# A change to a kernel

A Trainium2 kernel in raw Bass. Each change is traced through the code before it is run; then its result is given, and at the end why.

## The kernel

This version passes the check below. Parts that the changes do not touch are left out, as marked.

~~~python
from contextlib import ExitStack
import numpy as np
import concourse.bass as bass
from concourse import mybir
F32 = mybir.dt.float32
BF16 = mybir.dt.bfloat16
F32R = mybir.dt.float32r
U32 = mybir.dt.uint32
ALU = mybir.AluOpType
ACT = mybir.ActivationFunctionType
AX = mybir.AxisListType
P = 128
B = 32
# ... lines 14 to 21 left out
NG = B // 4
# ... lines 23 to 29 left out
NX = 4
N = B * S
CAP = N // NX
COLS = 2 * B + NG
FLAT = 3 * B
UNIT = 9
ROWS = 256
CT = (N + NX * (ROWS - 1)) // ROWS
UT = (N - CAP + NX * (ROWS - 1)) // ROWS
FIXED = -(-N // ROWS)
DEPTH = 4
TILES = -(-(CT + UT) // DEPTH) * DEPTH
RN = CT * ROWS
# ... lines 43 to 49 left out
EARLY = -(-(N - N // NG - NX * (ROWS - 1)) // ROWS)
NOWHERE = 2.0 ** 14
AWAY = 2.0 ** 17
KTH = CT
CONSTS = dict(valid=COLS, ids=COLS, away=COLS, seg=NX * COLS, seg9=NX * UNIT, seg96=NX * FLAT, quarter=4, rank=NX, base=2 * NX,
              kth=KTH, tile=TILES, rows=TILES, lane=1, one=2 * NX)
CWIDTH = sum(CONSTS.values())
# ... lines 57 to 81 left out
class Routed:
    def __init__(self, sb):
# ... lines 84 to 88 left out
        self.before = sb("before", [P, P])
        self.ones = sb("ones", [P, P])
        self.ident = sb("ident", [P, P])
        self.by_token = sb("by_token", [P, COLS, NE])
        self.OH = sb("OH", [P, 2, NX, COLS])
        self.key = sb("key", [P, NX, COLS])
        self.pmax = sb("pmax", [P, COLS, 2])
        self.meta = sb("meta", [P, 2, COLS, 2])
        self.pos = sb("pos", [P, 2, COLS], U32)
# ... lines 98 to 102 left out
        self.first = sb("first", [P, 2 * NX])
        self.used = sb("used", [P, 2 * NX + 1])
        self.past = sb("past", [P, EARLY, NX - 1])
        self.tex = sb("tex", [P, EARLY])
        self.wrow = sb("wrow", [P, TILES], U32)
        self.lrow = sb("lrow", [P, TILES], U32)
def count_tiles(dve, K, done, ne):
    C, bc = K.c, lambda x, shape: x.broadcast_to(shape)
    done(dve.tensor_tensor(K.more[:, 0:ne, :], bc(K.counts[:, 0:ne].rearrange("p (e a) -> p e a", a=1), [P, ne, KTH]),
                           bc(C["kth"].rearrange("p (a k) -> p a k", a=1), [P, ne, KTH]), ALU.is_gt))
    done(dve.tensor_reduce(K.nt[:, 0:ne], K.more[:, 0:ne, :], AX.X, ALU.add))
def place_tiles(dve, K, done, ne, lo, hi, past, moved, tex, start):
    C, bc = K.c, lambda x, shape: x.broadcast_to(shape)
    m, nj = hi - lo, ne - 1
    at = slice(lo - start, hi - start)
    tile = bc(C["tile"][:, at].rearrange("p (t a) -> p t a", a=1), [P, m, nj])
    each = lambda x: bc(x.rearrange("p (a e) -> p a e", a=1), [P, m, nj])
    done(dve.tensor_tensor(past, tile, each(K.first[:, 0:nj]), ALU.is_ge))
    done(dve.tensor_reduce(tex, past, AX.X, ALU.add))
    done(dve.tensor_scalar(K.wrow[:, lo:hi], tex, float(P), C["lane"], ALU.mult, ALU.add))
    done(dve.tensor_tensor(moved, past, each(K.skip[:, 0:nj]), ALU.mult))
    done(dve.tensor_reduce(tex, moved, AX.X, ALU.add))
    if start:
        done(dve.scalar_tensor_tensor(tex, bc(K.used[:, 0:1], [P, m]), float(ROWS), tex, ALU.mult, ALU.add))
    done(dve.tensor_tensor(K.lrow[:, lo:hi], tex, C["rows"][:, at], ALU.add))
# ... lines 128 to 133 left out
def attention(nc, A, K, rows_d, sorted_d, list_d, out):
    ctx = ExitStack()
    with ctx:
        def sb(name, shape, dt=F32):
            return ctx.enter_context(nc.sbuf_tensor(name, shape, dt))
        def ps(name, shape, dt=F32):
            return ctx.enter_context(nc.psum_tensor(name, shape, dt))
        def sem(name):
            return ctx.enter_context(nc.semaphore(name))
        def sems(name, n):
            return [sem(f"{name}{i}") for i in range(n)]
        ident, by_token, C = K.ident, K.by_token, K.c
# ... lines 146 to 205 left out
        first_in, consts_in = sem("first_in"), sem("consts_in")
        base_set, late_set = sem("base_set"), sem("late_set")
        consts_set = sem("consts_set")
        zeroed, vt_zeroed = sem("zeroed"), sem("vt_zeroed")
# ... lines 210 to 214 left out
        r_filled, r_emptied = sem("r_filled"), sem("r_emptied")
        steps = sem("steps")
# ... lines 217 to 219 left out
        xn_ready, xnt_ready = sem("xn_ready"), sem("xnt_ready")
        rr_ready, rrt_ready = sem("rr_ready"), sem("rrt_ready")
        tails_copied = sem("tails_copied")
        nmax_ready = sem("nmax_ready")
        mrow_in = sems("mrow_in", 2)
        exps, masked = sem("exps"), sem("masked")
        usbt_copied = sem("usbt_copied")
        xn2_ready, xn2t_ready = sem("xn2_ready"), sem("xn2t_ready")
        rows_out = sems("rows_out", 2)
        tails_out = sem("tails_out")
        nobody_set, padded = sem("nobody_set"), sem("padded")
        z_ready, e_ready, oh_ready, pos_ready = sem("z_ready"), sem("e_ready"), sem("oh_ready"), sem("pos_ready")
        listed = sem("listed")
        staged, ready, sorted_out = sems("staged", 2), sem("stage_ready"), sems("sorted_out", 2)
        stage_set = sem("stage_set")
        first = ((w_emb, "w_emb"), (base, "base"), (biasb, "biasb"), (ident, "ident"))
        loads = ((w_qkv, "w_qkv"), (cosw, "cosw"), (sinw, "sinw"), (masks, "masks"), (tmask_f, "tmask"), (w_o, "w_o"), (w_r, "w_r"),
                 (K.consts, "rconsts"), (K.before, "before"))
# ... lines 238 to 254 left out
        def staged_by(n):
            return sum(16 * (GROUP if m % GROUP < GROUP - 1 else GROUP + 3) for m in range(n % 2, n + 1, 2))
        @block.sync
        def _(sp):
# ... lines 259 to 284 left out
            for t in map(Turn, range(TURNS)):
# ... lines 286 to 288 left out
                if t.t == 0:
                    load_x(0)
                    for dst, src in first:
# ... lines 292 to 353 left out
        def _(pe):
            pe.wait_ge(first_in, 16 * len(first))
# ... lines 356 to 458 left out
            def rank(u):
# ... lines 460 to 462 left out
                pe.matmul(g[:, 0:n], K.before[:], mine, start=True, stop=True)
# ... lines 464 to 571 left out
        def _(act):
            act = nc.scalar
            act.wait_ge(consts_set, n_set)
            def take(use, i):
                act.wait_ge(g_filled[bank(use, i)], nth(use, i))
                return G[bank(use, i)]
            def emptied(use, i, ins):
                ins.then_inc(g_emptied[bank(use, i)], 1)
            def copy_tokens(use, i, dst, tiles):
                g = take(use, i)
                emptied(use, i, act.activation(dst[0:KC, :, :], g[0:KC, 0:2 * tiles * P].rearrange("p (c t) -> p c t", c=2), ACT.Copy))
            def copy_values(use, i, k):
                g = take(use, i)
# ... lines 585 to 588 left out
            def attended(b, j):
                g = take(f"PV{j}", b)
                emptied(f"PV{j}", b, act.activation(Usb[b % 2][:, j, :], g[:, 0:S], ACT.Copy))
            def copy_heads(b, c):
                g = take(f"KQ{c}", b)
                emptied(f"KQ{c}", b, act.activation(QKT[b % 3][:, 2 * c:2 * c + 2, 0:2 * P],
                                                    g[:].rearrange("p (j t) -> p j t", j=2), ACT.Copy))
            for t in map(Turn, range(TURNS)):
# ... lines 597 to 610 left out
                if t.tail[1] is not None:
# ... lines 612 to 614 left out
                    for use, lo, n in (("KQt0", 0, 4), ("KQt1", 4, 2)):
                        src = take(use, g)
# ... lines 617 to 645 left out
                if t.mid is not None:
                    if t.mid:
                        act.wait_ge(mrow_in[(t.mid - 1) % 2], 112 * ((t.mid - 1) // 2 + 1))
                    g = take("MT", t.mid)
# ... lines 650 to 652 left out
                if t.tail[0] is not None:
                    g = t.tail[0]
                    src = take("Vt", g)
# ... lines 656 to 662 left out
        def _(pool):
# ... lines 664 to 692 left out
            for t in map(Turn, range(TURNS)):
# ... lines 694 to 738 left out
                if n is not None:
# ... lines 740 to 749 left out
                    pool.tensor_copy(stage[:].bitcast(U32)[:, half, :, RC + 1], C["ids"][:, cs]).then_inc(ready, 1)
# ... lines 751 to 758 left out
        def _(dve):
# ... lines 760 to 769 left out
            dve.wait_ge(first_in, 16 * len(first))
# ... lines 771 to 776 left out
            for kind in range(2):
                dve.tensor_copy(K.meta[:, kind, :, 1], C["ids"]).then_inc(late_set, 1)
            dve.tensor_copy(K.cnt[:], C["base"][:, 0:NX]).then_inc(base_set, 1)
            made = 0
            def done(ins):
                nonlocal made
                made += 1
                ins.then_inc(steps, 1)
                return made
# ... lines 786 to 792 left out
            def take(use, i):
                dve.wait_ge(g_filled[bank(use, i)], nth(use, i))
                return G[bank(use, i)]
# ... lines 796 to 810 left out
            def scale(which, k, dst, src):
                return dve.tensor_scalar(dst, src, mv[:, which, k, 0:1], rstd[:, which, k:k + 1], ALU.subtract, ALU.mult)
            def scale_twice(which, k, dst, src):
                scale(which, k, dst[:, 0:P], src[:, 0:P])
                twice = lambda x: x.rearrange("p (a d) -> p a d", d=D - P)
                return scale(which, k, twice(dst[:, P:DX]), twice(src[:, P:D]).broadcast_to([P, 2, D - P]))
# ... lines 817 to 824 left out
            def rotate(use, i, k, a, b):
                g = take(use, i)
                pair = lambda x: x.rearrange("p (m two) -> p m two", two=2)
                dve.tensor_tensor(a, g[:, 0:2 * D], cosw[:, k, :], ALU.mult)
                emptied(use, i, dve.tensor_tensor(pair(b), pair(g[:, 0:2 * D])[:, :, ::-1], pair(sinw[:, k, :]), ALU.mult))
            def divide(use, i, k, dst):
                g = take(use, i)
# ... lines 832 to 834 left out
                emptied(use, i, dve.tensor_tensor(dst.rearrange("p (h d) -> p h d", d=HD), heads[:, :, 0:HD],
                                                  rec[:, k, :].rearrange("p (h a) -> p h a", a=1).broadcast_to([P, HEADS, HD]), ALU.mult))
            bc = lambda x, shape: x.broadcast_to(shape)
# ... lines 838 to 841 left out
            order = bc(C["rank"].rearrange("p (a b e) -> p a b e", a=1, b=1), [P, UNIT, 2, NX])
# ... lines 843 to 848 left out
            def choose(u):
# ... lines 850 to 853 left out
                then(dve.tensor_tensor(ez[:], ez[:], per_choice(mx[:]), ALU.mult))
                then(dve.tensor_reduce(pmax, ez[:], AX.X, ALU.max))
                then(dve.tensor_tensor(z[:], ez[:], per_choice(pmax), ALU.is_equal))
                then(dve.tensor_tensor(z[:], z[:], order, ALU.mult))
                then(dve.tensor_reduce(total[:], z[:], AX.X, ALU.max))
                for kind in range(2):
                    ins = dve.tensor_tensor(OH[:, kind, :, cols(u)].rearrange("p e c -> p c e"),
                                            bc(total[:, :, kind:kind + 1], [P, UNIT, NX]), order[:, :, 0, :], ALU.is_equal)
                then(ins)
                valid = bc(C["valid"][:, cols(u)].rearrange("p (a c) -> p a c", a=1), per_unit)
                dve.tensor_tensor(OH[:, 1, :, cols(u)], OH[:, 1, :, cols(u)], valid, ALU.mult)
                dve.tensor_tensor(OH[:, 0, :, cols(u)], OH[:, 0, :, cols(u)], valid, ALU.mult).then_inc(oh_ready, 1)
            def position(u):
# ... lines 867 to 869 left out
                dve.tensor_tensor(K.key[:, :, cols(u)], mine, bc(pmax[:, :, 0].rearrange("p (a c) -> p a c", a=1), per_unit), ALU.mult)
                then(dve.reciprocal(mx[:], pmax))
                dve.tensor_tensor(K.meta[:, :, cols(u), 0].rearrange("p s c -> p c s"), pmax, mx[:], ALU.mult)
                g = take("RK", u)
                then(dve.tensor_tensor_scan(flat(run_[:]), C["seg9"], g[:, n:2 * n], 0.0, ALU.mult, ALU.add))
# ... lines 875 to 878 left out
                then(dve.tensor_tensor(rk[:], rk[:], mine, ALU.mult))
                then(dve.tensor_tensor(K.cnt[:], K.cnt[:], run_[:, :, UNIT - 1], ALU.add))
                then(dve.tensor_reduce(posf[:], rk[:].rearrange("p e c -> p c e"), AX.X, ALU.add))
                dve.tensor_tensor(K.pos[:, 0, cols(u)], posf[:], C["away"][:, cols(u)], ALU.add).then_inc(pos_ready, 1)
            def early_tiles():
                then(dve.tensor_tensor(K.counts[:, 0:NX], K.cnt[:], C["base"][:, 0:NX], ALU.subtract))
                then(dve.tensor_scalar(K.counts[:, 0:NX], K.counts[:, 0:NX], float(1 - ROWS), None, ALU.add))
                count_tiles(dve, K, then, NX)
                dve.tensor_scalar(K.skip[:, 0:NX], K.nt[:, 0:NX], -float(ROWS), float(RN), ALU.mult, ALU.add)
                dve.memset(K.used[:], 0.0)
                then(dve.tensor_tensor_scan(K.first[:, 0:NX], C["one"][:, 0:NX], K.nt[:, 0:NX], 0.0, ALU.mult, ALU.add))
                place_tiles(dve, K, then, NX, 0, EARLY, K.past[:], K.past[:], K.tex[:], 0)
                then(dve.tensor_scalar(K.first[:, 0:NX], K.first[:, 0:NX], float(EARLY), None, ALU.min))
                dve.tensor_copy(K.used[:, 0:1], K.first[:, 0:1])
                then(dve.tensor_tensor(K.used[:, 1:NX], K.first[:, 1:NX], K.first[:, 0:NX - 1], ALU.subtract))
            for t in map(Turn, range(TURNS)):
                if t.t == 0:
                    aggr(LN1T, 1, norm_tail(0))
                if t.end is not None:
                    b = t.end
                    g = take("WO", b)
                    x = h[b % 8][:].rearrange("p t d -> p (t d)")
                    emptied("WO", b, dve.tensor_tensor(x, g[:, 0:2 * D], x, ALU.add))
                if t.tail[9] is not None:
                    g = take("WOt", t.tail[9])
# ... lines 904 to 916 left out
                if t.new is not None:
# ... lines 918 to 920 left out
                    g = take("E0", b)
# ... lines 922 to 932 left out
                if t.new is not None:
                    b = t.new
                    g = take("E1", b)
# ... lines 936 to 981 left out
                if t.tail[10] is not None:
                    g = take("RTt", t.tail[10])
# ... lines 984 to 988 left out
                if t.end is not None:
                    g = take("RT", t.end)
# ... lines 991 to 1003 left out
                    if g:
                        dve.wait_ge(rrt_ready, g)
                    rotate("QKt", g, 2, ropeAt[:], ropeBt[:])
                g = (t.t + 1) // 4
                if t.t % 4 == 3 and g < NG:
                    aggr(LN1T, 1, norm_tail(g))
                    scale_tail(g)
class Tile:
    def __init__(self, quad, i, since=None):
        self.since = since
        self.quad, self.i, self.n, self.par = quad, i, quad * DEPTH + i, i % 2
        self.number = self.n if isinstance(quad, int) else None
        self.opens = self.number == 0 or self.number is None and i == 0
        self.closes = i == DEPTH - 1 and (self.number is None or self.number == STATIC - 1)
    def before(self, k):
        return Tile(self.quad, self.i - k) if self.i >= k else Tile(self.quad - 1, self.i - k + DEPTH)
    def next(self):
        return Tile(self.quad + (self.i + 1) // DEPTH, (self.i + 1) % DEPTH)
    def at_least(self, n):
        return self.number is None or self.number >= n
    def sorted(self):
        return self.number is not None and self.number < EARLY
    def gathers(self):
        return (self.quad - len(range(self.i, EARLY, DEPTH))) * 32 + 32
    def lists(self):
        return (self.quad - len(range(self.i, EARLY, DEPTH))) * 16 + 16
    def based(self):
        return self.at_least(FIXED)
# ... lines 1032 to 1043 stand in the diff
    last, since = load_last(eng)
    with eng.Fori(STATIC // DEPTH, TILES // DEPTH) as quad:
        with eng.If(quad < last + 1):
            for i in range(DEPTH):
                body(Tile(quad, i))
        with eng.Else():
            eng.nop()
    finish(Tile(last, DEPTH - 1, since))
def experts(nc, A, K, rows_d, sorted_d, list_d, out):
    ctx = ExitStack()
    with ctx:
        def sb(name, shape, dt=F32):
            return ctx.enter_context(nc.sbuf_tensor(name, shape, dt))
        def ps(name):
            return ctx.enter_context(nc.psum_tensor(name, [P, 512], F32))
        def sem(name):
            return ctx.enter_context(nc.semaphore(name))
        def sems(name, n=DEPTH):
            return [sem(f"{name}{i}") for i in range(n)]
        C, eye, OH, key = K.c, K.ident, K.OH, K.key
        T = sb("T", [P, NX])
        cand = sb("cand", [P, NX])
        step = sb("step", [P, 1])
        gain = sb("gain", [P, NX])
        part = sb("part", [P, NX])
        need = sb("need", [P, NX])
        flag = sb("flag", [P, NX, COLS])
        tie = sb("tie", [P, NX, COLS])
        tie96 = sb("tie96", [P, NX, FLAT])
        run96 = sb("run96", [P, NX, FLAT])
        rk96 = sb("rk96", [P, NX, FLAT])
        mine96 = sb("mine96", [P, NX, NG, 4])
        run_ = sb("run", [P, NX, COLS])
        rk = sb("rk", [P, NX, COLS])
        posf = sb("posf", [P, COLS])
        drop = sb("drop", [P, COLS])
        wrow, lrow, counts, first = K.wrow, K.lrow, K.counts, K.first
        past = sb("late_past", [P, TILES - EARLY, 2 * NX - 1])
        moved = sb("late_moved", [P, TILES - EARLY, 2 * NX - 1])
        tex = sb("late_tex", [P, TILES - EARLY])
# ... lines 1084 to 1089 stand in the diff
        W = [sb(f"W{i}", [P, WCOLS]) for i in range(DEPTH)]
        X = [sb(f"X{i}", [P, 2, RW]) for i in range(DEPTH)]
        base = [sb(f"base_rows{i}", [P, 2, D]) for i in range(DEPTH)]
        XH = [sb(f"XH{i}", [P, 2 * ROWS], F32R) for i in range(2)]
        XL = [sb(f"XL{i}", [P, ROWS], F32R) for i in range(2)]
        Wh = [sb(f"Wh{i}", [P, 2 * FF], F32R) for i in range(2)]
        Wl = [sb(f"Wl{i}", [P, 2 * FF], F32R) for i in range(2)]
        Gl = [sb(f"Gl{i}", [P, FC, ROWS]) for i in range(2)]
        Yb = sb("Yb", [P, 2, D])
        Y = [sb(f"Y{i}", [P, 2, D]) for i in range(DEPTH)]
        xt_ps, in_col, of_col = (ps(f"{x}_ps") for x in ("xt", "in_col", "of_col"))
        y_ps = [ps(f"y_ps{i}") for i in range(2)]
        h_ps = [ps(f"h_ps{i}") for i in range(3)]
        cnt_ps = in_col[:, 448:448 + NX]
# ... lines 1104 to 1110 stand in the diff
        w_in, w2_in = sems("w_in"), sems("w2_in")
        gid_ready, sid_ready = sem("gid_ready"), sem("sid_ready")
        x_in, sorted_in = sems("rows_in"), sems("sorted_in")
        base_in = sems("base_in")
        xt_filled, xh_ready, xt_ready = sem("xt_filled"), sem("xh_ready"), sem("xt_ready")
        wh_ready, wl_ready = sem("wh_ready"), sem("wl_ready")
        h_filled, g_ready = sem("h_filled"), sem("g_ready")
        y_filled, yb_ready, y_ready = sem("y_filled"), sem("yb_ready"), sem("y_ready")
        y_out = sems("y_out")
        apart = {e: sem(f"apart_{i}") for i, e in enumerate((nc.sync.engine, nc.gpsimd.engine))}
        def wait_apart(eng, semaphore, value):
            eng.wait_ge(semaphore, value)
            if not isinstance(value, int):
                eng.sem_inc(apart[eng.engine], 1)
        block = ctx.enter_context(nc.Block())
        out_rows = out.rearrange("b s d -> (b s) d")
        all_rows = rows_d.rearrange("b s d -> (b s) d")
        def load_last(eng):
            if eng is not nc.vector:
                eng.wait_ge(placed, 2)
            last = eng.value_load(last_quad[0:1, 0:1], min_val=STATIC // DEPTH - 1, max_val=TILES // DEPTH - 1)
            if eng is not nc.vector:
                return last, None
            first = len(range(DEPTH - 1, FIXED, DEPTH))
            return last, eng.value_load(last_quad[0:1, 1:2], min_val=STATIC // DEPTH - 1 - first, max_val=TILES // DEPTH - 1 - first)
        def halves(w, half):
            return w[:, 0:2 * FF].rearrange("p (c h f) -> p c h f", c=2, h=2)[:, :, half, :]
        @block.sync
        def _(sp):
            def load_w(t):
                row = sp.value_load(wrow[0:1, bass.ds(t.n, 1)], min_val=0, max_val=(2 * NX - 1) * P)
# ... lines 1142 to 1145 left out
            def load_sorted(t):
                if t.number >= DEPTH:
                    sp.wait_ge(sid_ready, t.n - (DEPTH - 1))
                row = sp.value_load(lrow[0:1, bass.ds(t.n, 1)], min_val=0, max_val=NX * RN - ROWS)
                sp.dma_start(X[t.i][:], sorted_d[bass.ds(row, ROWS), :].rearrange("(p k) c -> p k c", k=2)).then_inc(sorted_in[t.i], 16)
            def load_list(t):
                if t.at_least(EARLY + DEPTH):
                    wait_apart(sp, list_in[t.i], t.lists() - 16)
                row = sp.value_load(lrow[0:1, bass.ds(t.n, 1)], min_val=0, max_val=2 * NX * RN - ROWS)
                sp.dma_start(L[:, bass.ds(t.n * 4, 4)], list_d[bass.ds(row, ROWS), :].rearrange("(p k) c -> p (k c)", k=2)).then_inc(list_in[t.i], 16)
            def body(t):
                if t.number == 0:
                    for i in range(DEPTH):
                        load_w(Tile(0, i))
                if t.at_least(DEPTH):
                    if t.number == EARLY:
                        sp.wait_ge(placed, 1)
                        sp.wait_ge(listed, 16 * UNIT)
                    if t.number == FIXED:
                        sp.wait_ge(placed, 2)
                        sp.wait_ge(spread_out, 16 * COLS)
# ... lines 1167 to 1172 left out
        def _(pool):
            for c in range(COLS - UNIT, COLS):
                send_ids(pool, K, list_d, 0, c, listed)
            for x in base:
                pool.memset(x[:], 0.0).then_inc(cleared, 1)
            pool.wait_ge(cleared, DEPTH)
            pool.sem_inc(gid_ready, EARLY)
            def list_ids(t):
                return L[:, bass.ds(t.n * 4, 4)].rearrange("p (k c) -> p k c", c=2)[:, :, 1]
            def pick(t):
                wait_apart(pool, list_in[t.i], t.lists())
                if t.at_least(EARLY + 2):
                    wait_apart(pool, x_in[(t.i - 2) % DEPTH], t.before(2).gathers())
                pool.tensor_copy(gid[t.par][:], list_ids(t)).then_inc(gid_ready, 1)
            def gather(t):
                if t.number is None:
                    pick(t)
                wait_apart(pool, y_ready, t.n - (DEPTH - 1))
                if t.number is not None and t.number < EARLY + DEPTH:
                    pool.wait_ge(sid_ready, t.n - (DEPTH - 1))
                wait_apart(pool, gid_ready, t.n + 1)
                for k in range(2):
                    pool.indirect_dma_start(X[t.i][:, k, 0:RC], None, all_rows, bass.IndirectOffsetOnAxis(gid[t.par][:, k:k + 1], 0),
                                            bounds_check=N - 1, oob_is_err=False).then_inc(x_in[t.i], 16)
            def number(t):
                if t.at_least(DEPTH):
                    wait_apart(pool, y_out[t.i], t.quad * 32)
                if t.sorted():
                    pool.wait_ge(sorted_in[t.i], t.quad * 16 + 16)
                ids = X[t.i][:].bitcast(U32)[:, :, RC + 1] if t.sorted() else list_ids(t)
# ... lines 1203 to 1210 stand in the diff
                    pool.indirect_dma_start(base[t.i][:, k, :], None, out_rows, bass.IndirectOffsetOnAxis(sid[t.i][:, k:k + 1], 0),
                                            bounds_check=N - 1, oob_is_err=False).then_inc(base_in[t.i], 16)
            def send(t):
                wait_apart(pool, y_ready, t.n + 1)
                if not t.based():
                    wait_apart(pool, sid_ready, t.n + 1)
                for k in range(2):
                    pool.indirect_dma_start(out_rows, bass.IndirectOffsetOnAxis(sid[t.i][:, k:k + 1], 0), Y[t.i][:, k, :],
                                            None, bounds_check=N - 1, oob_is_err=False).then_inc(y_out[t.i], 16)
            def body(t):
                if not t.sorted():
                    gather(t)
                if t.number is None:
                    fetch(t.before(1))
                    send(t.before(2))
                elif t.n >= 3:
                    send(t.before(3))
                    if t.n >= FIXED + 2:
                        fetch(t.before(2))
                if t.number is not None and t.number < STATIC - 1:
                    if t.number >= EARLY - 1:
# ... lines 1232 to 1240 stand in the diff
                    send(t.before(2))
                    fetch(t.before(1))
            def finish(t):
                fetch(t)
                send(t.before(1))
                send(t)
                for e in y_out:
                    wait_apart(pool, e, t.quad * 32 + 32)
            tiles(pool, body, load_last, finish)
        @block.tensor
        def _(pe):
            def turn(t):
                if t.sorted():
                    pe.wait_ge(sorted_in[t.i], t.quad * 16 + 16)
                else:
                    pe.wait_ge(x_in[t.i], t.gathers())
                if t.at_least(1):
                    pe.wait_ge(xt_ready, t.n)
                for k in range(2):
                    pe.transpose(xt_ps[:, k * P:(k + 1) * P], X[t.i][:, k, 0:P], eye[:])
                    mm = pe.transpose(xt_ps[:, ROWS + k * P:ROWS + (k + 1) * P],
                                      X[t.i][:, k, P:DX], eye[:])
                mm.then_inc(xt_filled, 1)
            def up(t):
                for f in range(FC):
                    if f == 0 or f == FC // 2:
                        pe.wait_ge(wl_ready, t.n * 2 + 1 + f // (FC // 2))
                    if f == 0:
                        pe.wait_ge(xt_ready, t.n + 1)
                    if not (t.number == 0 and f < 3):
# ... lines 1271 to 1273 left out
                    products = ((Wh, a, xa), (Wh, a, xl), (Wl, a, xa), (Wh, b, xb), (Wl, b, xb))
                    for k, (w, cols, x) in enumerate(products):
                        mm = pe.matmul(h_ps[f % 3][:, 0:ROWS], w[t.par][:, cols], x, start=(k == 0), stop=(k == len(products) - 1))
                    mm.then_inc(h_filled, 1)
            def down(t, k):
                if k == 0:
                    pe.wait_ge(g_ready, t.n * FC + FC)
                    pe.wait_ge(w2_in[t.i], t.quad * 16 + 16)
                    if t.at_least(2):
                        pe.wait_ge(yb_ready, t.n - 1)
                for f in range(FC):
                    mm = pe.matmul(y_ps[t.par][:, k * D:(k + 1) * D], Gl[t.par][:, f, k * P:(k + 1) * P],
                                   W[t.i][:, W2O + f * D:W2O + (f + 1) * D], start=(f == 0), stop=(f == FC - 1))
                if k == 1:
                    mm.then_inc(y_filled, 1)
            def ranks(k, src, n):
                pe.wait_ge(ranks_in, k + 1)
                pe.matmul(in_col[:, 0:n], K.before[:], src, start=True, stop=True)
                pe.matmul(of_col[:, 0:n], K.ones[:], src, start=True, stop=True).then_inc(ranks_out, 1)
            def count(n):
                pe.wait_ge(part_ready, n + 1)
                pe.matmul(cnt_ps, K.ones[:], part[:], start=True, stop=True).then_inc(counted, 1)
            def body(t):
                searching = t.number is not None and t.number < SEARCH
                if t.opens:
                    turn(t)
                    if t.number is None:
                        down(t.before(1), 0)
# ... lines 1302 to 1326 stand in the diff
            act = nc.scalar
            def split(t, half):
                if t.at_least(2):
                    act.wait_ge(h_filled, (t.n - 1) * FC)
                act.wait_ge(w_in[t.i], t.quad * 16 + 16)
                act.activation(halves(Wh[t.par], half), halves(W[t.i], half), ACT.Copy).then_inc(wh_ready, 1)
            def turned(t):
                act.wait_ge(xt_filled, t.n + 1)
                if t.at_least(2):
                    act.wait_ge(h_filled, (t.n - 1) * FC)
                act.activation(XH[t.par][:], xt_ps[:], ACT.Copy).then_inc(xh_ready, 1)
            def body(t):
                if t.opens:
                    split(t, 0)
                    split(t, 1)
                    turned(t)
                if t.at_least(2):
                    act.wait_ge(y_filled, t.n - 1)
                for f in range(FC):
                    act.wait_ge(h_filled, t.n * FC + f + 1)
                    act.activation(Gl[t.par][:, f, :], h_ps[f % 3][:, 0:ROWS], ACT.Gelu,
                                   bias=W[t.i][:, B1O + f:B1O + f + 1]).then_inc(g_ready, 1)
                    if not t.closes and f == 2:
                        split(t.next(), 0)
                if not t.closes:
                    turned(t.next())
                    split(t.next(), 1)
            tiles(act, body, load_last, lambda t: None)
        @block.vector
        def _(dve):
            made = 0
            def done(ins):
                nonlocal made
                made += 1
                ins.then_inc(v, 1)
                dve.wait_ge(v, made)
            bc = lambda x, shape: x.broadcast_to(shape)
            by_e = lambda x: bc(x.rearrange("p (e a) -> p e a", a=1), [P, NX, COLS])
            by_c = lambda x: bc(x.rearrange("p (a c) -> p a c", a=1), [P, NX, COLS])
            over_e = lambda x: x.rearrange("p e c -> p c e")
            flat = lambda x: x.rearrange("p e c -> p (e c)")
            def table(ne, lo, hi):
                count_tiles(dve, K, done, ne)
                done(dve.tensor_tensor(K.skip[:, 0:ne], K.nt[:, 0:ne], K.used[:, 1:ne + 1], ALU.subtract))
                dve.tensor_scalar(K.skip[:, 0:ne], K.skip[:, 0:ne], -float(ROWS), float(RN), ALU.mult, ALU.add)
                done(dve.tensor_tensor(K.nt[:, 0:ne], K.nt[:, 0:ne], K.used[:, 0:ne], ALU.subtract))
                done(dve.tensor_tensor_scan(first[:, 0:ne], C["one"][:, 0:ne], K.nt[:, 0:ne], 0.0, ALU.mult, ALU.add))
                at = slice(lo - EARLY, hi - EARLY)
                place_tiles(dve, K, done, ne, lo, hi, past[:, at, 0:ne - 1], moved[:, at, 0:ne - 1], tex[:, at], EARLY)
            done(dve.tensor_tensor(counts[:, 0:NX], K.cnt[:], C["base"][:, 0:NX], ALU.subtract))
            table(NX, EARLY, FIXED)
            dve.sem_inc(placed, 1)
# ... lines 1379 to 1390 left out
            quarter = bc(C["quarter"].rearrange("p (a q) -> p a q", a=1), [P, NX * NG, 4])
            def turned(t):
                dve.wait_ge(xh_ready, t.n + 1)
                dve.tensor_tensor(XL[t.par][:], xt_ps[:, 0:ROWS], XH[t.par][:, 0:ROWS], ALU.subtract)
                low, cols = slice(D - P, P), slice(ROWS, 2 * ROWS)
                dve.tensor_tensor(XH[t.par][low, cols], xt_ps[low, cols], XH[t.par][low, cols], ALU.subtract).then_inc(xt_ready, 1)
            def split(t, half):
                dve.wait_ge(wh_ready, t.n * 2 + (half + 1))
                if t.at_least(2):
                    dve.wait_ge(h_filled, (t.n - 1) * FC)
                dve.tensor_tensor(halves(Wl[t.par], half), halves(W[t.i], half), halves(Wh[t.par], half),
                                  ALU.subtract).then_inc(wl_ready, 1)
            def finish_tile(t):
                if t.at_least(1):
                    dve.wait_ge(y_ready, t.n)
                dve.wait_ge(y_filled, t.n + 1)
                b2 = W[t.i][:, B2O:B2O + D].rearrange("p (a d) -> p a d", a=1).broadcast_to([P, 2, D])
                dve.tensor_tensor(Yb[:], y_ps[t.par][:, 0:2 * D].rearrange("p (t d) -> p t d", d=D), b2, ALU.add).then_inc(yb_ready, 1)
                if t.at_least(DEPTH):
                    dve.wait_ge(y_out[t.i], t.quad * 32)
                if t.based():
                    dve.wait_ge(base_in[t.i], t.bases())
                dve.wait_ge(yb_ready, t.n + 1)
                for k in range(2):
                    rest = base[t.i][:, k, :] if t.based() else X[t.i][:, k, DX:RC]
                    by = X[t.i][:, k, RC:RC + 1] if t.sorted() else L[:, bass.ds(t.n * 4 + 2 * k, 1)]
                    ins = dve.scalar_tensor_tensor(Y[t.i][:, k, :], Yb[:, k, :], by, rest, ALU.mult, ALU.add)
                ins.then_inc(y_ready, 1)
            def test():
                done(dve.tensor_scalar(cand[:], T[:], step[:, 0:1], None, ALU.add))
                done(dve.tensor_tensor(flag[:], key[:], by_e(cand[:]), ALU.is_ge))
                dve.tensor_reduce(part[:], flag[:], AX.X, ALU.add).then_inc(part_ready, 1)
            def take(k):
                dve.wait_ge(counted, k + 1)
                done(dve.tensor_scalar(gain[:], cnt_ps, float(CAP), step[:, 0:1], ALU.is_ge, ALU.mult))
                dve.tensor_scalar(step[:], step[:], 0.5, None, ALU.mult)
                done(dve.tensor_tensor(T[:], T[:], gain[:], ALU.add))
            def ties():
                done(dve.tensor_tensor(flag[:], key[:], by_e(T[:]), ALU.is_gt))
                dve.tensor_reduce(part[:], flag[:], AX.X, ALU.add).then_inc(part_ready, 1)
                done(dve.tensor_tensor(tie[:], key[:], by_e(T[:]), ALU.is_equal))
                done(dve.tensor_tensor(tie[:], tie[:], OH[:, 0], ALU.mult))
                dve.tensor_copy(full96(tie96[:]), full(tie[:]))
# ... lines 1434 to 1440 stand in the diff
                done(dve.tensor_tensor_scan(flat(run96[:]), C["seg96"], of_col[:, 0:n], 0.0, ALU.mult, ALU.add))
                done(dve.tensor_tensor(flat(rk96[:]), flat(run96[:]), of_col[:, 0:n], ALU.subtract))
                done(dve.tensor_tensor(flat(rk96[:]), flat(rk96[:]), in_col[:, 0:n], ALU.add))
                dve.tensor_copy(full(rk[:]), full96(rk96[:]))
                m = mine96[:].rearrange("p e g q -> p (e g) q")
                done(dve.tensor_tensor(m, tails96(rk96[:]), quarter, ALU.mult))
                done(dve.tensor_reduce(whole(rk[:])[:, :, 8], m, AX.X, ALU.add))
                done(dve.tensor_tensor(rk[:], rk[:], by_e(need[:]), ALU.is_ge))
                done(dve.tensor_tensor(rk[:], rk[:], tie[:], ALU.mult))
                done(dve.tensor_tensor(flag[:], key[:], by_e(T[:]), ALU.is_lt))
                done(dve.tensor_tensor(flag[:], flag[:], OH[:, 0], ALU.mult))
                done(dve.tensor_tensor(flag[:], flag[:], rk[:], ALU.add))
                done(dve.tensor_reduce(drop[:], over_e(flag[:]), AX.X, ALU.add))
                done(dve.tensor_tensor(OH[:, 1], OH[:, 1], by_c(drop[:]), ALU.mult))
                dve.sem_inc(ranks_in, 1)
            def unique_rows():
                dve.wait_ge(ranks_out, 2)
                n = NX * COLS
                done(dve.tensor_tensor_scan(flat(run_[:]), C["seg"], of_col[:, 0:n], 0.0, ALU.mult, ALU.add))
                done(dve.tensor_tensor(flat(rk[:]), flat(run_[:]), of_col[:, 0:n], ALU.subtract))
                done(dve.tensor_tensor(flat(rk[:]), flat(rk[:]), in_col[:, 0:n], ALU.add))
                done(dve.tensor_tensor(rk[:], rk[:], by_e(C["base"][:, NX:2 * NX]), ALU.add))
                done(dve.tensor_tensor(rk[:], rk[:], OH[:, 1], ALU.mult))
# ... lines 1464 to 1472 stand in the diff
                done(dve.tensor_reduce(end_f[:], quads_f[:], AX.X, ALU.add))
                done(dve.tensor_scalar(last_quad[:, 0:1], end_f[:], float(STATIC // DEPTH), -1.0, ALU.max, ALU.add))
                done(dve.tensor_scalar(last_quad[:, 1:2], end_f[:], float(STATIC // DEPTH), -1.0 - len(range(DEPTH - 1, FIXED, DEPTH)), ALU.max, ALU.add))
                dve.sem_inc(placed, 1)
            def body(t):
                searching = t.number is not None and t.number < SEARCH
                if t.opens:
                    split(t, 0)
                    split(t, 1)
                    turned(t)
# ... lines 1483 to 1491 stand in the diff
                    drops()
                if t.number == PLACE:
# ... lines 1494 to 1513 stand in the diff
    with ctx:
        K = Routed(lambda name, shape, dt=F32: ctx.enter_context(nc.sbuf_tensor(name, shape, dt)))
        rows_d = nc.dram_tensor("rows_d", [B, S, RC], F32).ap()
        sorted_d = nc.dram_tensor("sorted_d", [NX * RN, RW], F32).ap()
        list_d = nc.dram_tensor("list_d", [2 * NX * RN, 2], F32).ap()
        attention(nc, A, K, rows_d, sorted_d, list_d, out)
        experts(nc, A, K, rows_d, sorted_d, list_d, out)
    return nc
IN_NAMES = ["xT", "txt", "ident", "masks", "tmask", "cosw", "sinw", "base", "biasb", "w_emb", "w_qkv", "w_o", "w_r", "rconsts", "before", "experts"]
def layout(I):
    a = {k: np.asarray(v) for k, v in I.items()}
    side, pp = 14, 16
    x = a["x"].reshape(B, side, pp, side, pp, 3).transpose(0, 5, 2, 4, 1, 3).reshape(B, EC, P, NPATCH)
    xT = np.zeros((B, P, EC, NPATCH + 1), np.float32)
    xT[:, :, :, 1:] = x.transpose(0, 2, 1, 3)
    o = {"xT": xT, "txt": a["txt"]}
    o["ident"] = np.eye(P, dtype=np.float32)
    i = np.arange(P)
    o["masks"] = np.where(i[None, :] > i[:, None], BIG, 0.0).astype(np.float32)
    o["tmask"] = np.where(i[None, :TL] > i[:, None] % SLOT, BIG, 0.0).astype(np.float32)
    inv = (1.0 / np.float32(10000.0) ** (np.arange(D // 2, dtype=np.float32) * np.float32(2.0) / np.float32(D))).astype(np.float32)
    ang = (np.concatenate([np.arange(2 * P), 2 * P + np.arange(P) % SLOT]).astype(np.float32)[:, None] * inv[None, :]).astype(np.float32)
    cos = np.repeat(np.cos(ang).astype(np.float32), 2, 1)
    sin = np.repeat(np.sin(ang).astype(np.float32), 2, 1) * np.tile(np.float32([-1, 1]), D // 2)
    tiles = lambda t: np.ascontiguousarray(np.tile(t, (1, 2)).reshape(3, P, 2 * D).transpose(1, 0, 2)).astype(np.float32)
    o["cosw"], o["sinw"] = tiles(cos), tiles(sin)
    pos = np.zeros((2 * P, D), np.float32)
# ... lines 1541 to 1553 left out
    lane, col = np.arange(P)[:, None], np.arange(COLS)[None, :]
# ... lines 1555 to 1564 left out
    o["before"] = (lane < np.arange(P)[None, :]).astype(np.float32)
# ... lines 1566 to 1587 left out
~~~

## The check

Each version is built for the chip and then run in the instruction-level simulator with its race detector on. The run must end, and the outputs must be finite and agree with the reference within bounds. A version can fail by a data race, a semaphore race, a deadlock, NaN or inf, wrong values, a read of memory that it has not written, or a refusal by the build. The simulator fills memory that was never written with NaN and refuses most reads of bytes that still belong to an earlier tile. The race detector takes semaphore waits and drains, with what follows from them, as order. Queue order serves between TensorE's matmuls and transposes, except in the row-tile case below; on another engine it does not order a compute instruction's write after an earlier compute instruction's read, whatever the distance. It also counts as data races, when nothing orders them, two engines on one PSUM bank and 32-partition quadrant, reads included; two matmuls from different row tiles of one tiling mode into one bank and quadrant; and two Pool instructions in which different Q7 cores both read or both write the same 16 partitions, the cores being counted from each operand's start partition. A wait on an engine's compute instruction covers its earlier compute instructions. Most reads of SBUF or PSUM bytes last written under another tensor's name are refused, padding included.

## Change 1, to the kernel above

~~~diff
--- before.py
+++ after.py
@@ -1032,12 +1032,12 @@
     def bases(self):
         since = self.quad - len(range(self.i, FIXED, DEPTH)) if self.since is None else self.since
         return since * 32 + 32
-STATIC = -(-CT // DEPTH) * DEPTH
-SEARCH, TESTS = 9, 3
-TIES, DROPS, PLACE = SEARCH, SEARCH + 1, SEARCH + 2
-SPREAD = SEARCH + 4
-BEFORE = [sum(5 if n < EARLY else 2 for n in range(SPREAD, t)) for t in range(FIXED - 3)]
-assert SEARCH * TESTS >= 27 and BEFORE[-1] >= COLS
+STATIC = (-(-CT // DEPTH) + 1) * DEPTH
+LEAD, SEARCH, TESTS = 6, 7, 3
+TIES, DROPS, PLACE = SEARCH, SEARCH + 1, SEARCH + 3
+SPREAD = PLACE + 1
+BEFORE = [sum(4 if n < EARLY else 3 for n in range(SPREAD, t)) for t in range(FIXED - 2)]
+assert LEAD + SEARCH * TESTS >= 27 and BEFORE[-1] >= COLS
 def tiles(eng, body, load_last, finish):
     for n in range(STATIC):
         body(Tile(n // DEPTH, n % DEPTH))
@@ -1084,6 +1084,8 @@
         last_quad = sb("last_quad", [1, 2], U32)
         end_f = sb("end_f", [1, 1])
         quads_f = sb("quads_f", [1, TILES // DEPTH])
+        turns_f = sb("turns_f", [1, CT + 1 - FIXED])
+        turns = sb("turns", [1, CT + 1 - FIXED], U32)
         L = sb("L", [P, TILES * 4])
         gid = [sb(f"gid{i}", [P, 2], U32) for i in range(2)]
         sid = [sb(f"sid{i}", [P, 2], U32) for i in range(DEPTH)]
@@ -1104,7 +1106,7 @@
         v = sem("v_steps")
         part_ready, counted = sem("part_ready"), sem("counted")
         ranks_in, ranks_out = sem("ranks_in"), sem("ranks_out")
-        placed = sem("placed")
+        placed, ranked = sem("placed"), sem("ranked")
         cleared = sem("cleared")
         listed, spread_out = sem("last_listed"), sem("spread_out")
         list_in = sems("list_in")
@@ -1203,8 +1205,11 @@
                 pool.tensor_copy(sid[t.i][:], ids).then_inc(sid_ready, 1)
             def fetch(t):
                 if t.number is not None and t.number <= CT:
-                    for n in range(t.number - (DEPTH if t.number == FIXED else 1), t.number):
-                        wait_apart(pool, y_out[n % DEPTH], n // DEPTH * 32 + 32)
+                    if t.number == FIXED:
+                        pool.wait_ge(placed, 2)
+                    turned = pool.value_load(turns[0:1, t.number - FIXED:t.number - FIXED + 1], min_val=0, max_val=32)
+                    for n in range(t.number - DEPTH, t.number):
+                        wait_apart(pool, y_out[n % DEPTH], turned + n // DEPTH * 32)
                 number(t)
                 wait_apart(pool, sid_ready, t.n + 1)
                 for k in range(2):
@@ -1232,9 +1237,9 @@
                         pick(t.next())
                     if 2 <= t.n < FIXED + 2:
                         number(t.before(2))
-                if t.number is not None and SPREAD <= t.number < FIXED - 4:
+                if t.number is not None and SPREAD <= t.number < FIXED - 3:
                     if t.number == SPREAD:
-                        pool.wait_ge(placed, 2)
+                        pool.wait_ge(ranked, 1)
                     for c in range(min(BEFORE[t.number], COLS), min(BEFORE[t.number + 1], COLS)):
                         send_ids(pool, K, list_d, 1, c, spread_out)
                 if t.number == STATIC - 1:
@@ -1302,25 +1307,27 @@
                         down(t.before(1), 1)
                 up(t)
                 if searching:
-                    count(TESTS * t.n)
+                    count(LEAD + TESTS * t.n)
                 if t.number == TIES:
-                    count(TESTS * SEARCH)
+                    count(LEAD + TESTS * SEARCH)
                     ranks(0, tie96[:].rearrange("p e c -> p (e c)"), NX * FLAT)
-                if t.number == DROPS:
+                if t.number == DROPS + 1:
                     ranks(1, OH[:, 1].rearrange("p e c -> p (e c)"), NX * COLS)
                 if not t.closes:
                     turn(t.next())
                 if not t.opens:
                     down(t.before(1), 0)
                 if searching:
-                    count(TESTS * t.n + 1)
+                    count(LEAD + TESTS * t.n + 1)
                 if not t.opens:
                     down(t.before(1), 1)
                 if searching:
-                    count(TESTS * t.n + 2)
+                    count(LEAD + TESTS * t.n + 2)
             def finish(t):
                 down(t, 0)
                 down(t, 1)
+            for k in range(LEAD):
+                count(k)
             tiles(pe, body, load_last, finish)
         @block.scalar
         def _(act):
@@ -1434,7 +1441,7 @@
                 done(dve.tensor_tensor(tails96(tie96[:]), tail(tie[:]), quarter, ALU.mult))
                 dve.sem_inc(ranks_in, 1)
             def drops():
-                dve.wait_ge(counted, TESTS * SEARCH + 1)
+                dve.wait_ge(counted, LEAD + TESTS * SEARCH + 1)
                 done(dve.tensor_scalar(need[:], cnt_ps, -1.0, float(CAP), ALU.mult, ALU.add))
                 dve.wait_ge(ranks_out, 1)
                 n = NX * FLAT
@@ -1464,9 +1471,13 @@
                 done(dve.tensor_reduce(posf[:], over_e(rk[:]), AX.X, ALU.add))
                 done(dve.tensor_scalar(drop[:], drop[:], -AWAY, AWAY, ALU.mult, ALU.add))
                 done(dve.tensor_tensor(K.pos[:, 1, :], posf[:], drop[:], ALU.add))
+                dve.sem_inc(ranked, 1)
             def unique_tiles():
                 done(dve.tensor_copy(counts[:, NX:2 * NX], run_[:, :, COLS - 1]))
                 table(2 * NX, FIXED, TILES)
+                done(dve.tensor_tensor(turns_f[:], C["tile"][0:1, FIXED - EARLY:CT + 1 - EARLY],
+                                       first[0:1, NX - 1:NX].broadcast_to([1, CT + 1 - FIXED]), ALU.is_equal))
+                done(dve.tensor_scalar(turns[:], turns_f[:], 32.0, None, ALU.mult))
                 quads = C["tile"][0:1, 0:TILES:DEPTH]
                 done(dve.tensor_scalar(first[0:1, 2 * NX - 1:2 * NX], first[0:1, 2 * NX - 1:2 * NX], float(EARLY), None, ALU.add))
                 done(dve.tensor_tensor(quads_f[:], quads, first[0:1, 2 * NX - 1:2 * NX].broadcast_to([1, TILES // DEPTH]), ALU.is_lt))
@@ -1483,9 +1494,23 @@
                     if t.number is None:
                         finish_tile(t.before(1))
                 if t.number is not None and 0 < t.number <= SEARCH:
-                    take(TESTS * t.n - 1)
+                    take(LEAD + TESTS * t.n - 1)
                 if searching:
                     test()
+                if not t.closes:
+                    split(t.next(), 0)
+                if searching:
+                    take(LEAD + TESTS * t.n)
+                    test()
+                if not t.closes:
+                    turned(t.next())
+                if searching:
+                    take(LEAD + TESTS * t.n + 1)
+                    test()
+                if not t.closes:
+                    split(t.next(), 1)
+                if not t.opens:
+                    finish_tile(t.before(1))
                 if t.number == TIES:
                     ties()
                 if t.number == DROPS:
@@ -1494,20 +1519,9 @@
                     unique_rows()
                 if t.number == PLACE + 1:
                     unique_tiles()
-                if not t.closes:
-                    split(t.next(), 0)
-                if searching:
-                    take(TESTS * t.n)
-                    test()
-                if not t.closes:
-                    turned(t.next())
-                if searching:
-                    take(TESTS * t.n + 1)
-                    test()
-                if not t.closes:
-                    split(t.next(), 1)
-                if not t.opens:
-                    finish_tile(t.before(1))
+            for k in range(LEAD):
+                test()
+                take(k)
             tiles(dve, body, load_last, finish_tile)
 def build(nc, A, out):
     ctx = ExitStack()
~~~

### Trace

**Step 1. The hunks in order.**
1. Constants: `STATIC` gains one quad. `LEAD, SEARCH, TESTS = 6, 7, 3`, so `TIES=7`, `DROPS=8`, `PLACE=10`, `SPREAD=11`. `BEFORE` has new rates and length.
2. New SBUF tensors `turns_f`, `turns`, each `[1, CT+1-FIXED]`.
3. New semaphore `ranked`.
4. `fetch`: waits on `y_out` of four tiles, with a value read from `turns`.
5. Pool: the spread window ends one tile later and starts on `ranked`.
6. PE: six leading `count`s, shifted indices; `ranks(1, ...)` moves to `DROPS + 1`; `count`/`ranks(0, ...)` stay at `TIES`.
7. DVE `drops`: the `counted` value is shifted by `LEAD`.
8. `unique_rows` increments `ranked`; `unique_tiles` fills `turns`.
9. DVE body: `ties`, `drops`, `unique_rows`, `unique_tiles` move behind `split`, `turned` and `finish_tile`; six leading `test`/`take` pairs.

**Step 2. Do the asserts still hold?** `6 + 7*3 = 27` holds. S is not printed. With E = EARLY and F = FIXED, the old assert gives 5(E-13) + 2(F-4-E) >= 72, that is 3E + 2F >= 145. The new one needs 4(E-11) + 3(F-3-E) >= 72, that is E + 3F >= 125. E=26, F=34 gives 146 and 128; E=25, F=35 gives 145 and 130. F exceeds E by roughly eight or nine tiles here, so the new assert holds wherever the old one did.

**Step 3. The leading tests.** DVE runs `test(); take(k)` for k = 0..5, PE runs `count(k)`. `test` raises `part_ready` to k+1, PE's `count(k)` waits for that and raises `counted` to k+1, and `take(k)` waits for it. PE's next write of `cnt_ps` waits for `part_ready` k+2, which comes after `take`'s read has been closed by `done`. The next write of `part` follows the wait on `counted`. Both directions are ordered. `T` and `step` are first set in lines left out.

**Step 4. A middle search tile, t = 3.** DVE: `take(14)`, `test` (`part_ready` 16), `split(4,0)`, `take(15)`, `test`, `turned(4)`, `take(16)`, `test`, `split(4,1)`, `finish_tile(2)`. PE: `up(3)`, `count(15)`, `turn(4)`, `down(2,0)`, `count(16)`, `down(2,1)`, `count(17)`. `count(15)` needs `part_ready` 16, given before DVE's `turned(4)`. `count(16)` needs 17, given after `take(15)`, also before `turned(4)`. So PE reaches `turn(4)` without needing anything that DVE does after `turned(4)`. No cycle in the search tiles.

**Step 5. The tile TIES = 7. Does PE's unchanged place still match DVE's moved one?**
The 27 tests, numbered 0 to 26, have raised `part_ready` to 27 by the end of tile 6. At tile 7 `searching` is false.

PE body(7), in queue order: `up(7)`; then `if t.number == TIES: count(LEAD + TESTS * SEARCH)`, which is `count(27)` and begins with `pe.wait_ge(part_ready, n + 1)`, that is 28; then `ranks(0, ...)`, waiting for `ranks_in` 1; only then `turn(t.next())`, which is `turn(8)`. The 28th increment of `part_ready` is in `ties()`.

DVE body(7): `take(26)`; `split(8,0)`; `turned(8)`; `split(8,1)`; `finish_tile(6)`; and only then `ties()`. `turned(8)` begins with `dve.wait_ge(xh_ready, t.n + 1)`, that is 9.

Who makes `xh_ready` 9? ACT's `turned(8)`, after `act.wait_ge(xt_filled, t.n + 1)`, that is `xt_filled` 9. Each `turn` raises `xt_filled` by one: `turn(0)` at opening, then one `turn(t.next())` per body, so the ninth is `turn(8)` in PE body(7). That sits behind `count(27)`.

The circle is PE `count(27)` → DVE `ties()` → DVE `turned(8)` → ACT `turned(8)` → PE `turn(8)` → behind PE `count(27)`.

**Step 6. Is there a way out?** Could `closes` skip `turned(8)` or `turn(8)`? For tile 7, i = 3 is `DEPTH - 1`, but `closes` also needs number == `STATIC - 1`, which is not 7, so both run. Could another engine raise `part_ready`? Its printed increments are only in `test` and `ties`, both on DVE. Could PE pass `turn(8)` ahead of its wait? The TensorE page of the Trainium skill says its queue pulls only LDWEIGHTS ahead while MATMULs keep program order, and `turn` stands behind the semaphore wait in that stream. Does DVE reach `turned(8)` at all? `split(8,0)` needs `wh_ready` 17, which ACT gives at f == 2 of body(7) from PE's `up(7)`, and that precedes `count(27)`. So both engines arrive and stop. Before the change, `ties()` stood ahead of `split` and `turned` in the DVE body, so `part_ready` and `ranks_in` came first.

**Step 7. `drops` and the second ranking.** DVE's `drops()` now ends body(8), and PE's `ranks(1, ...)` moved to tile 9, ahead of `turn(10)`. DVE's body(8) needs only `turn(9)`, from PE body(8). This pair was shifted consistently; the `TIES` pair was not.

**Step 8. `fetch` and `turns`.** `turns` is written by DVE under `done`, before the second `placed` increment; Pool waits `placed` 2 at FIXED before the first `value_load`. `first[NX - 1]`, counted from EARLY, is compared with `C["tile"]` over FIXED..CT, so 32 marks the first second-choice tile. For that tile u, the wait asks all writes of u-4..u-1; `send(u-1)` is issued as `send(t.before(3))` ahead of `fetch(t.before(2))`. For 0, it asks only for writes one round earlier, which each slot reaches by itself. No fault is seen there.

**Step 9. The spread.** `ranked` comes after the `done` on `K.pos[:, 1, :]`. The last spread tile is FIXED-4, and Pool first needs list FIXED in `pick` at body FIXED-1, so SP's wait on `spread_out` can be met.

**Step 10. Weighing.** The circle at tile 7 does not depend on timing or data. It is met before `turns`, the spread or any second-choice tile comes into use. The forecast is a hang with PE, DVE and ACT waiting on each other at tile 7.

Verdict before the run: it deadlocks (chance of passing: 3 in 100).

### Result

The version deadlocked.

~~~text
DeadlockException: Deadlock detected!
simulate(): machine quiescent with 19 timeline(s) still parked — deadlock:
  Core 0: DVE waits for ACT, ACT waits for PE, PE waits for DVE.
  The program has branches, so an instruction said to be still to come may never run.
  Core 0: DVE is stuck at I-22068 (TensorTensor, kernel.py:1401): xh_ready (Sem206) is 8 and must be >= 9. ACT I-20655 (Activation, kernel.py:1344) would add 1, but comes 1 instruction after I-20654, where ACT is stuck; 39 more instructions would add to it.
  Core 0: ACT is stuck at I-20654 (EventSemaphore, just before kernel.py:1344): xt_filled (Sem205) is 8 and must be >= 9. PE I-17892 (Matmult, kernel.py:1266) would add 1, but comes 7 instructions after I-17883, where PE is stuck; 39 more instructions would add to it.
  Core 0: PE is stuck at I-17883 (Matmult, kernel.py:1300): part_ready (Sem170) is 27 and must be >= 28. DVE I-22082 (TensorReduce, kernel.py:1437) would add 1, but comes 10 instructions after I-22068, where DVE is stuck.
  Core 0: PL is stuck at I-16158 (E
~~~

## Trying a fix

Step 5 found this circle: DVE line 1401 is `turned(8)` wanting `xh_ready` 9, ACT line 1344 wants `xt_filled` 9, and PE line 1300 is `count(27)` wanting `part_ready` 28 from `ties()`. PE needs `count(27)` and `ranks(0, ...)` one body later, matching the shifted `ranks(1, ...)`; `ties()` stays moved.

~~~diff
--- before.py
+++ after.py
@@ -1309,5 +1309,5 @@
                 if searching:
                     count(LEAD + TESTS * t.n)
-                if t.number == TIES:
+                if t.number == TIES + 1:
                     count(LEAD + TESTS * SEARCH)
                     ranks(0, tie96[:].rearrange("p e c -> p (e c)"), NX * FLAT)
~~~

PE now issues `turn(8)` and both `down` halves of tile 6 before `count(27)`, so DVE can reach `ties()`. In tile 8 the ranking still precedes `turn(9)`, and DVE's `turned(9)` waits on that, so `drops()` reads `cnt_ps` after PE has left the `in_col` bank. The risk is a fault the hang hid: `turns` in `fetch`, the narrower spread window, or the extra static quad. None shows in the printed lines. Chance of passing: 85 in 100.

The patched version passed the check.

The run confirms that moving `count(27)` and `ranks(0, ...)` behind `turn(8)` cures the hang; the patched version was not run on a chip. No order is added: PE only takes these two one body later, and `ties()` keeps its new place. Moving `ties()` back ahead of `turned` would undo part of the change. The forecast's "narrower spread window" is false: the old window was 13 to FIXED-5, the new one is 11 to FIXED-4.

## Why change 1 failed

A wait in one engine's stream holds back everything issued behind it, so the producer it waits for must not itself need any of that later work. Before the change `ties()` stood ahead of `split` and `turned` in the DVE body, so it needed nothing issued behind PE's count. The rule comes from the code's own semaphore waits and each engine's program order. Those waits would hang a chip too (not run).

The trace in hindsight. Steps 5 and 6 decided it, and they hold.

Step 7 is false in "DVE's body(8) needs only `turn(9)`". `finish_tile(7)` there also waits for `y_filled` 8 from `down(7, 1)`, and `split(9,0)` needs `wh_ready` through `up(8)`. All are issued in PE body(8), ahead of `ranks(1, ...)` in body(9), so its conclusion about the second ranking stands.

Step 5 left out a second edge: `finish_tile(6)` before `ties()` needs `down(6, 1)`, also behind `count(27)`. The patch frees that one too.

Step 2's distance between EARLY and FIXED is an estimate, since S is left out. Step 3 rests on left-out setup of `T` and `step`. No second fault was named, and the patched version passed with the `fetch` and spread code of steps 8 and 9 unchanged.

To carry over. When a producer is moved later within one engine's loop body, find the consumer's place in the other engine's body and check that nothing the producer now waits for is issued behind that consumer; here it was enough to issue the PE count and the first ranking one tile later, behind `turn(8)` and `down(6, 1)`.
